# A change to a kernel

A Trainium2 kernel in Tile. Each change is traced through the code before it is run; then its result is given, and at the end why.

## The inputs

The reference program's inputs, by name, type and shape:

~~~text
x: float32 [32, 96, 56, 56]
L0_conv_w1: float32 [576, 96, 1, 1]
L0_conv_g1: float32 [576]
L0_conv_b1: float32 [576]
L0_conv_m1: float32 [576]
L0_conv_v1: float32 [576]
L0_conv_w2: float32 [576, 1, 3, 3]
L0_conv_g2: float32 [576]
L0_conv_b2: float32 [576]
L0_conv_m2: float32 [576]
L0_conv_v2: float32 [576]
L0_conv_se_w1: float32 [24, 576, 1, 1]
L0_conv_se_b1: float32 [24]
L0_conv_se_w2: float32 [576, 24, 1, 1]
L0_conv_se_b2: float32 [576]
L0_conv_w3: float32 [96, 576, 1, 1]
L0_conv_g3: float32 [96]
L0_conv_b3: float32 [96]
L0_conv_m3: float32 [96]
L0_conv_v3: float32 [96]
L1_conv_ln_g: float32 [2, 96]
L1_conv_ln_b: float32 [2, 96]
L1_conv_in_w: float32 [2, 96, 384]
L1_conv_conv_w: float32 [2, 192, 4]
L1_conv_conv_b: float32 [2, 192]
L1_conv_xproj_w: float32 [2, 192, 38]
L1_conv_dt_w: float32 [2, 6, 192]
L1_conv_dt_b: float32 [2, 192]
L1_conv_A_log: float32 [2, 192, 16]
L1_conv_Dp: float32 [2, 192]
L1_conv_out_w: float32 [2, 192, 96]
L1_conv_gp_w: float32 [96, 96]
L1_conv_gp_b: float32 [96]
L1_conv_fus_w: float32 [96, 192]
L1_conv_fus_b: float32 [96]
L1_conv_bn_g: float32 [96]
L1_conv_bn_b: float32 [96]
~~~

## The kernel

This version passes the check below. Parts that the changes do not touch are left out, as marked.

~~~python
import math
from contextlib import ExitStack
import numpy as np
import concourse.bass as bass
import concourse.tile as tile
from concourse import bass_isa, mybir
from concourse._compat import with_exitstack
from concourse.masks import make_identity
F32 = mybir.dt.float32
AF = mybir.ActivationFunctionType
ALU = mybir.AluOpType
AX = mybir.AxisListType
PSUM = bass.MemoryType.PSUM
DRAM = bass.MemoryType.DRAM
EPS = 1e-5
B, C, H, W = 32, 96, 56, 56
L = H * W
HID, RED = 576, 24
NCT = 5
CTP = [128, 128, 128, 128, 64]
NL, NS, DIN, RANK, KC = 2, 16, 192, 6, 4
LC = 784
HB = LC // 2
LP = 512
NQ = L // LC
RB = HB // W
DG = 8
DB, SN = 32, 4
SG = NS // SN
NB = DIN // 64
NT = 2 * NB * SG
TK = 112
NK = LC // TK
ROUND = 12582912.0
PE_TILES = (0, 1)
FOLD = NCT - 1
SEEN = [(ct, r) for ct in PE_TILES for r in range(4)] + [(ct, 0) for ct in range(NCT) if ct not in PE_TILES]
NSEE = len(SEEN)
G1, B1, M1, V1, G2, B2, M2, V2, SEB2, TAP = 0, 1, 2, 3, 4, 5, 6, 7, 8, 9
NHP = TAP + 9
G3, B3, M3, V3, GPB, FUSB, BNG, BNB, LNG, LNB = 0, 1, 2, 3, 4, 5, 6, 7, 8, 10
NCP = 12
@with_exitstack
def conv_mamba_kernel(ctx, tc, a, out):
    nc = tc.nc
    v, s, g, pe, sp = nc.vector, nc.scalar, nc.gpsimd, nc.tensor, nc.sync
    const = ctx.enter_context(tc.tile_pool(name="const", bufs=1))
    dram = ctx.enter_context(tc.tile_pool(name="dram", bufs=1, space=DRAM))
    def halves(ap):
        return ap.rearrange("p (a l) -> p a l", a=2)
    x1d = [out[b] for b in range(B)]
    pred = [dram.tile([C, L], F32, name=f"pred{b}", tag=f"pred{b}") for b in range(B)]
    def load(name, shape):
        t = const.tile(list(shape), F32, name=name, tag=name)
        sp.dma_start(t, a[name])
        return t
    cp = load("cp", [C, NCP])
    epsc = const.tile([128, 1], F32, name="epsc", tag="epsc")
# ... lines 59 to 61 left out
    g2 = const.tile([C, B], F32, name="g2", tag="g2")
    stats = const.tile([C, 2, B * NQ * 2], F32, name="stats", tag="stats")
    pivot = const.tile([C, 1], F32, name="pivot", tag="pivot")
    def bn_fold(pool, gam, bet, mean, var, p, n, name):
        inv = pool.tile([p, n], F32, name=f"inv{name}", tag=f"inv{name}")
        sh = pool.tile([p, n], F32, name=f"sh{name}", tag=f"sh{name}")
        s.activation(inv, var, AF.Sqrt, bias=epsc[:p])
        v.reciprocal(inv, inv)
        v.tensor_mul(inv, inv, gam)
        v.tensor_mul(sh, mean, inv)
        v.tensor_sub(sh, bet, sh)
        return inv, sh
    with ExitStack() as ph:
        wts = ph.enter_context(tc.tile_pool(name="l0w", bufs=1))
        small = ph.enter_context(tc.tile_pool(name="l0s", bufs=2))
        xin = ph.enter_context(tc.tile_pool(name="l0x", bufs=3))
        hp3 = ph.enter_context(tc.tile_pool(name="l0hp", bufs=1))
        hid = ph.enter_context(tc.tile_pool(name="l0h", bufs=13))
        xo = ph.enter_context(tc.tile_pool(name="l0o", bufs=2))
        dps = ph.enter_context(tc.tile_pool(name="l0d", bufs=4, space=PSUM))
        mm = ph.enter_context(tc.tile_pool(name="mm", bufs=2, space=PSUM))
        def banks(name):
            return mm.tile([128, 2, 512], F32, name=name, tag="mm")
        def loadw(name, shape):
            t = wts.tile(list(shape), F32, name=name, tag=name)
            sp.dma_start(t, a[name])
            return t
        def wtile(name, shape):
            return wts.tile(list(shape), F32, name=name, tag=name)
        NPER = 3 + C + RED
# ... lines 92 to 99 left out
        def fake_quant(w, p, shape, name):
            mx = small.tile([p, 1], F32, name=f"mx{name}", tag=f"mx{name}", bufs=1)
            sc = small.tile([p, 1], F32, name=f"sc{name}", tag=f"sc{name}", bufs=1)
            rs = small.tile([p, 1], F32, name=f"rs{name}", tag=f"rs{name}", bufs=1)
            q = small.tile([p, *shape], F32, name=f"q{name}", tag=f"q{name}", bufs=1)
# ... lines 105 to 114 left out
        xs, maps, h2s, pools, se = {}, {}, {}, {}, {}
        def load_x(b):
            if b < B:
                xs[b] = xin.tile([C, L], F32, name=f"x{b}", tag="x")
                sp.dma_start(xs[b], a["x"][b])
# ... lines 120 to 129 left out
        turn = wtile("turn", [128, NSEE, NPER])
# ... lines 131 to 141 left out
        def folded(name, t):
            to = wtile(name, [128, t.shape[-1]])
            for h in range(2):
                sp.dma_start(to[h * 64 : h * 64 + 64], t[:64])
            return to
# ... lines 147 to 158 left out
        diag = wtile("diag", [128, len(PE_TILES), 9, 32])
# ... lines 160 to 162 left out
        NHB = 3
        hpad = []
        for i in range(NHB):
            t = hp3.tile([128, H + 2, W + 2], F32, name=f"hpad{i}", tag=f"hpad{i}")
            v.memset(t, 0.0)
            hpad.append(t)
        hfold = hp3.tile([128, H // 2 + 2, W + 2], F32, name="hfold", tag="hfold")
# ... lines 170 to 210 left out
        def h2(b, ct, half):
            t = h2s[b, ct, half] = hid.tile([128, 4, HB], F32, name=f"h2_{b}_{ct}_{half}", tag="h2")
            return t
        def pooled(b, ct, r, half):
            if b not in pools:
                pools[b] = small.tile([128, 2, NSEE], F32, name=f"pool{b}", tag="pool", bufs=3)
            return pools[b][:, half, SEEN.index((ct, r)) : SEEN.index((ct, r)) + 1]
        def taps_pe(b, ct, half):
# ... lines 219 to 221 left out
            ps = [dps.tile([128, 512], F32, name=f"dw_{b}_{ct}_{half}_{r}", tag="dw") for r in range(4)]
# ... lines 223 to 233 left out
            for r in range(4):
# ... lines 235 to 237 left out
                )
        def taps_dve(b, ct, half, ts):
            if not 0 <= b < B:
                return
# ... lines 242 to 245 left out
            for t in ts:
# ... lines 247 to 252 left out
                else:
                    v.scalar_tensor_tensor(acc, src, tap, acc, ALU.mult, ALU.add)
        def taps_fold(b, ts):
            if not 0 <= b < B:
                return
# ... lines 258 to 267 left out
        def silu_dve(b, ct, half):
            if not 0 <= b < B:
                return
            e = SEEN.index((ct, 0))
            t = h2s[b, ct, half]
            s.activation(t, t, AF.Silu, bias=tsh[:, e], scale=tinv[:, e], accum_out=pooled(b, ct, 0, half))
        def squeeze(b):
            if not 0 <= b < B:
                return
            d = se[b] = {}
            hsum = d["hsum"] = small.tile([128, NSEE], F32, name=f"hsum{b}", tag="hsum")
            pool = pools.pop(b)
            v.tensor_add(hsum[:, : NSEE - 1], pool[:, 0, : NSEE - 1], pool[:, 1, : NSEE - 1])
            v.tensor_copy(hsum[:, NSEE - 1 :], pool[:, 0, NSEE - 1 :])
        def excite1(b):
            if not 0 <= b < B:
                return
            d = se[b]
            p1 = banks(f"se1_{b}")
            for e in range(NSEE):
                pe.matmul(p1[:RED, 0, 0:1], tsew1[:, e, :], d["hsum"][:, e : e + 1], start=e == 0, stop=e == NSEE - 1)
            s1 = d["s1"] = small.tile([RED, 1], F32, name=f"s1_{b}", tag="s1")
            s.activation(s1, p1[:RED, 0, 0:1], AF.Silu, bias=seb1, scale=1.0 / L)
        def excite2(b):
            if not 0 <= b < B:
                return
            d = se[b]
            p2 = banks(f"se2_{b}")
            for e in range(NSEE):
                pe.matmul(p2[:, 0, e : e + 1], tsew2[:, e, :], d["s1"], start=True, stop=True)
            gate = d["gate"] = small.tile([128, NSEE], F32, name=f"gate{b}", tag="gate")
            v.tensor_add(gate, tseb.rearrange("p e o -> p (e o)"), p2[:, 0, :NSEE])
            s.activation(gate, gate, AF.Sigmoid)
        def gated_w3(b):
            if not 0 <= b < B:
                return
            w3s = se[b]["w3s"] = small.tile([128, NSEE, C], F32, name=f"w3s{b}", tag="w3s", bufs=1)
            v.tensor_mul(w3s, tw3, se[b]["gate"].unsqueeze(2).to_broadcast([128, NSEE, C]))
            se[b]["xsum"] = small.tile([C, NQ], F32, name=f"xsum{b}", tag="xsum")
        def project(b, half):
            if not 0 <= b < B:
                return
            w3s = se[b]["w3s"]
            for q in (2 * half, 2 * half + 1):
                ps = banks(f"c3_{b}_{q}")
                for k in range(2):
                    r = 2 * (q - 2 * half) + k
                    for ct in range(NCT):
                        e = SEEN.index((ct, r if ct in PE_TILES else 0))
                        p = slice(half * 64, half * 64 + 64) if ct == FOLD else slice(0, 128)
                        h = h2s[b, ct, 0 if ct == FOLD else half]
                        pe.matmul(ps[:C, k, :HB], w3s[p, e, :], h[p, r, :], start=ct == 0, stop=ct == NCT - 1)
                x1 = se[b]["x1", q] = xo.tile([C, LC], F32, name=f"x1_{b}_{q}", tag="x1")
                s.activation(halves(x1), ps[:C, :, :HB], AF.Identity, bias=sh3, scale=inv3)
                g.tensor_add(x1, x1, xs[b][:, q * LC : (q + 1) * LC])
                sp.dma_start(x1d[b][:, q * LC : (q + 1) * LC], x1)
        def sum_x(b, half):
            if not 0 <= b < B:
                return
            for q in (2 * half, 2 * half + 1):
                v.tensor_reduce(se[b]["xsum"][:, q : q + 1], se[b].pop(("x1", q)), AX.X, ALU.add)
            if half == 1:
                xm = se[b]["xm"] = small.tile([C, 1], F32, name=f"xmean{b}", tag="xmean")
                v.tensor_reduce(xm, se[b]["xsum"], AX.X, ALU.add)
        def global_branch(b):
# ... lines 333 to 337 left out
            gp = small.tile([C, 1], F32, name=f"gp{b}", tag="gp")
# ... lines 339 to 381 left out
    with ExitStack() as ph:
        wts = ph.enter_context(tc.tile_pool(name="l1w", bufs=1))
        dpool = ph.enter_context(tc.tile_pool(name="l1da", bufs=2, space=PSUM))
        cpool = ph.enter_context(tc.tile_pool(name="l1c", bufs=1, space=PSUM))
        ypool = ph.enter_context(tc.tile_pool(name="l1y", bufs=1, space=PSUM))
        pp = ph.enter_context(tc.tile_pool(name="l1p", bufs=2, space=PSUM))
        udram = ph.enter_context(tc.tile_pool(name="l1u", bufs=3, space=DRAM))
        init = ExitStack()
        once = init.enter_context(tc.tile_pool(name="l1i", bufs=1))
        def loadw(name, shape, pool=wts, by=sp):
            t = pool.tile(list(shape), F32, name=name, tag=name)
            by.dma_start(t, a[name])
            return t
        def bank(name):
            return pp.tile([128, 512], F32, name=name, tag="p")
        def wt(shape, tag, bufs, n):
            return work.tile(shape, F32, name=f"{tag}_{n}", tag=tag, bufs=bufs)
        cen = loadw("cen", [C, C])
        mean1 = loadw("mean1", [C, 1])
        inw = loadw("inw", [C, NL, 2 * DIN], once)
        oww = loadw("outw", [C, NL, 2, C], once)
        dpc = loadw("dp", [C, NL, 2, KC + 3], once)
        eye = wts.tile([128, 128], F32, name="eye", tag="eye")
        make_identity(nc, eye)
        rel = wts.tile([128, DB], F32, name="rel", tag="rel")
        v.tensor_reduce(rel, eye.rearrange("p (m s) -> p m s", s=SN), AX.X, ALU.add)
        def pieces():
            for k, c, o, hc, c0 in ((0, 64, 0, 0, 0), (1, DB, 0, 0, 64), (1, DB, DB, 1, 0), (2, 64, 0, 1, DB)):
                for h in range(2):
                    yield slice(h * 64 + o, h * 64 + o + c), k, h, slice(c0, c0 + c), hc
        outw = wts.tile([128, NL, NB, C], F32, name="outw", tag="outwb")
        dp = wts.tile([128, NL, NB, 2], F32, name="dp", tag="dpb")
        for to, k, h, src, hc in pieces():
            sp.dma_start(outw[to, :, k, :], a["outw"][src, :, hc, :])
            s.dma_start(dp[to, :, k, :], a["dp"][src, :, hc, KC + 1 : KC + 3])
        araw = loadw("acol", [128, NL, NT], once, s)
        move = once.tile([128, SG, DG, SN], F32, name="move", tag="move")
        v.tensor_copy(move, eye.rearrange("p (j s d) -> p j d s", j=SG, s=SN))
        acol = wts.tile([128, SG, NL, 2 * NB], F32, name="acol", tag="acolb")
        ps = bank("acol")
        for j in range(SG):
            for m in range(DB // DG):
                pe.matmul(
                    ps[m * 32 : m * 32 + 32, j * NL * 2 * NB : (j + 1) * NL * 2 * NB], move[:, j].rearrange("p d s -> p (d s)"),
                    araw[:, :, m :: DB // DG], start=True, stop=True,
                )
        s.activation(acol, ps[:, : SG * NL * 2 * NB].rearrange("p (j i t) -> p j i t", j=SG, i=NL), AF.Exp)
        v.tensor_scalar(acol, acol, -1.0, None, ALU.mult)
        wz = wts.tile([C + 1, NL, DIN], F32, name="wz", tag="wz")
        wx = wts.tile([C + 1, NL, KC, DIN], F32, name="wx", tag="wx")
        lnb = once.tile([C, NL, C + 1], F32, name="lnb", tag="lnb")
        v.memset(lnb, 0.0)
        inx = once.tile([C + 1, NL, DIN], F32, name="inx", tag="inx")
# ... lines 435 to 455 left out
        wbc = wts.tile([128, NL, NB, 64], F32, name="wbc", tag="wbc")
        g.memset(wbc, 0.0)
        wd = wts.tile([128, NL, NB, 64], F32, name="wd", tag="wd")
        g.memset(wd, 0.0)
        dd = wts.tile([128, NL, NB, 64], F32, name="dd", tag="dd")
        for to, k, h, src, hc in pieces():
# ... lines 462 to 467 left out
        outt = once.tile([C, DIN], F32, name="outt", tag="outt")
# ... lines 469 to 477 left out
        for k in range(NB):
            ps = bank(f"wf_{k}")
            for h in range(2):
                r = slice(h * 64, h * 64 + 64)
                pe.matmul(ps[r, :C], outt[:, k * 64 : k * 64 + 64], fusw[:, 0, :], start=True, stop=True)
            v.tensor_copy(outw[:, NL - 1, k, :], ps[:, :C])
        state = [wts.tile([128, NT], F32, name=f"state{i}", tag=f"state{i}") for i in range(NL)]
        xn = wts.tile([C + 1, KC - 1 + LC], F32, name="xn", tag="xn")
        g.memset(xn[C : C + 1, :], 1.0)
        tails = [wts.tile([C + 1, KC - 1], F32, name=f"tail{i}", tag=f"tail{i}") for i in range(NL)]
        init.close()
        work = ph.enter_context(tc.tile_pool(name="l1", bufs=1))
        MAIN = "natural_log_exp_and_others"
        nch = B * NQ
        TURNS = (range(NK - NK // 2), range(NK - NK // 2, NK))
        units = [(0, 0), (1, 0)]
        for c in range(2, nch):
            units += [(c, 0), (c - 2, 1)]
        units += [(nch - 2, 1), (nch - 1, 1)]
        data = [{} for _ in units]
        seqs = {}
        def through(t, func):
            s.activation(t, t, func)
            s.preload_act_table_set(MAIN)
        both = [slice(h * 64, h * 64 + 64) for h in range(2)]
        def cols(h):
            return slice(h * HB, h * HB + HB)
        def prepare(n):
            c, i = units[n]
            b, q = divmod(c, NQ)
            d = data[n]
            def load():
                if i == 0:
                    seqs[c, 0] = wt([C, LC], "seq0", 3, n)
                    sp.dma_start(seqs[c, 0], x1d[b][:, q * LC : (q + 1) * LC])
            def center(h):
                ps = d["cen", h] = bank(f"cen_{n}_{h}")
                pe.matmul(ps[:C, :HB], cen, seqs[c, i][:, cols(h)], start=True, stop=True)
            def square(h):
                if h == 0:
                    d["sq"] = wt([C, LC], "sq", 1, n)
                s.activation(d["sq"][:, cols(h)], d["cen", h][:C, :HB], AF.Square)
            def variance():
                ps = d["var"] = bank(f"var_{n}")
                for k in range(NK):
                    pe.matmul(ps[:TK, k : k + 1], d["sq"][:, k * TK : (k + 1) * TK], mean1, start=True, stop=True)
            def root():
                va = d["va"] = wt([TK, NK], "va", 1, n)
                rs = d["rs"] = d["var"][:TK, 16 : 16 + NK]
                s.activation(va, d["var"][:TK, :NK], AF.Identity, bias=epsc[:TK])
                s.activation(rs, va, AF.Ln)
                s.activation(rs, rs, AF.Exp, scale=-0.5)
                if q > 0:
                    s.copy(xn[:, : KC - 1], tails[i])
            def newton(step):
                va, rs = d["va"], d["rs"]
                if step == 0:
                    d["nw"] = wt([TK, NK], "nw", 1, n)
                    v.scalar_tensor_tensor(d["nw"], rs, -0.5, va, ALU.mult, ALU.mult)
                if step == 1:
                    v.tensor_mul(d["nw"], d["nw"], rs)
                if step == 2:
                    to = wt([TK, NK], "rs", 1, n)
                    v.scalar_tensor_tensor(to, d["nw"], 1.5, rs, ALU.add, ALU.mult)
                    d["rs"] = to
                    if q == 0:
                        g.memset(xn[:, : KC - 1], 0.0)
            def turn(m):
                ps = d["ct", m] = bank(f"ct_{n}_{m}")
                for k in TURNS[m]:
                    o = (k - TURNS[m][0]) * C
                    pe.matmul(ps[:TK, o : o + C], seqs[c, i][:, k * TK : (k + 1) * TK], cen, start=True, stop=True)
            def normalise(m):
                if m == 0:
                    d["xt"] = wt([TK, NK, C], "xt", 1, n)
                for k in TURNS[m]:
                    o = (k - TURNS[m][0]) * C
                    s.activation(d["xt"][:, k, :], d["ct", m][:TK, o : o + C], AF.Copy, scale=d["rs"][:, k : k + 1])
            def turn_back(h):
                ps = d["xn", h] = bank(f"xn_{n}_{h}")
                for k in range(NK):
                    lo, hi = max(k * TK, h * HB), min((k + 1) * TK, h * HB + HB)
                    if lo < hi:
                        pe.matmul(
                            ps[:C, lo - h * HB : hi - h * HB], d["xt"][:, k, :],
                            eye[:TK, lo - k * TK : hi - k * TK], start=True, stop=True,
                        )
            def normal(h):
                to = xn[:C, KC - 1 + h * HB : KC - 1 + h * HB + HB]
                s.copy(to, d["xn", h][:C, :HB])
            def trail():
                if q + 1 < NQ:
                    s.copy(tails[i], xn[:, LC:])
            def conv(k, taps):
                if taps[0] == 0:
                    d["xs", k] = bank(f"xs_{n}_{k}")
                for o in taps:
                    for h in range(2):
                        pe.matmul(
                            d["xs", k][h * 64 : h * 64 + 64, :HB], wx[:, i, o, k * 64 : k * 64 + 64],
                            xn[:, o + h * HB : o + h * HB + HB], start=o == 0, stop=o == KC - 1,
                        )
            def keep(tag, bufs, ps, k):
                if k == 0:
                    d[tag] = wt([128, NB, HB], tag, bufs, n)
                if tag == "dl":
                    s.activation(d[tag][:, k, :], d[ps, k][:, :HB], AF.Identity, bias=dp[:, i, k, 0:1])
                else:
                    s.copy(d[tag][:, k, :], d[ps, k][:, :HB])
            def gate(k):
                ps = d["zp", k] = bank(f"z_{n}_{k}")
                for h in range(2):
                    pe.matmul(
                        ps[h * 64 : h * 64 + 64, :HB], wz[:, i, k * 64 : k * 64 + 64],
                        xn[:, KC - 1 + h * HB : KC - 1 + h * HB + HB], start=True, stop=True,
                    )
            def project_bc():
                ps = d["bcp"] = bank(f"bc_{n}")
                for k in range(NB):
                    for r in both:
                        pe.matmul(ps[r, :HB], wbc[r, i, k], d["xc"][r, k, :], start=k == 0, stop=k == NB - 1)
            def store_bc():
                bc = d["bcs"] = wt([128, HB], "bcs", 1, n)
                s.copy(bc, d["bcp"][:, :HB])
                d["bc"] = udram.tile([2 * NS, LC], F32, name=f"bcd_{n}", tag="bcd")
                for h in range(2):
                    sp.dma_start(d["bc"][:, cols(h)], bc[h * 64 : h * 64 + 2 * NS, :])
            def project_dt(k):
                ps = d["dtp", k] = bank(f"dt_{n}_{k}")
                for r in both:
                    pe.matmul(ps[r, :HB], wd[r, i, k, :], d["bcs"][r, :], start=True, stop=True)
            def spread(tag, t, ks):
                if tag not in d:
                    d[tag] = udram.tile([DIN, LC], F32, name=f"{tag}d_{n}", tag=f"{tag}d")
                for h in range(2):
                    to = d[tag][:, cols(h)].rearrange("(k m) l -> m k l", k=NB)
                    sp.dma_start(to[:, ks], t[h * 64 : h * 64 + 64, ks])
            def softplus():
                through(d["dl"], AF.Softplus)
                spread("delta", d["dl"], slice(0, NB))
            def bring_x(k):
                d["up", k] = bank(f"up_{n}_{k}")
                s.copy(d["up", k][:, :HB], d["xc"][:, k])
            def input_u(k):
                if k == NB - 1:
                    d["us"] = wt([128, NB, HB], "us", 1, n)
                    g.tensor_mul(d["us"][:, k], d["dl"][:, k], d["xc"][:, k])
                    return
                v.tensor_mul(d["us"][:, k], d["dl"][:, k], d["up", k][:, :HB])
                spread("u", d["us"], slice(0, 1) if k == 0 else slice(1, NB))
            late, then = (9, 4) if n in (3, len(units) - 1) else (0, 0)
            steps = [(-4, load)]
            for h in range(2):
                steps += [(-1 + h + late, lambda h=h: center(h)), (-1 + 1 + h + late, lambda h=h: square(h))]
            steps += [(-1 + 2 + late, variance), (-1 + 3 + late, root), *[(t + late, lambda m=m: newton(m)) for m, t in enumerate((2, 2, 3))]]
            for h in range(2):
                steps += [(7 + h + then, lambda h=h: turn(h)), (8 + h + then, lambda h=h: normalise(h))]
                steps += [(9 + h + then, lambda h=h: turn_back(h)), (10 + h + then, lambda h=h: normal(h))]
            steps += [(11 + 3 + then, trail)]
            for k in range(NB):
                t = (12, 14, 16)[k] + then
                steps += [(t, lambda k=k: conv(k, (0, 1))), (t + 1, lambda k=k: conv(k, (2, 3)))]
                steps += [((14, 16, 18)[k] + then, lambda k=k: keep("xc", 3, "xs", k))]
            steps += [(18.5 + then, lambda: through(d["xc"], AF.Silu)), (20 + then, project_bc), (21 + then, store_bc)]
            for k in range(NB):
                steps += [((17, 19, 21)[k] + then, lambda k=k: gate(k)), ((18, 20, 22)[k] + then, lambda k=k: keep("z", 3, "zp", k))]
                steps += [((22, 22, 23)[k] + then, lambda k=k: project_dt(k)), ((23, 23, 24)[k] + then, lambda k=k: keep("dl", 1, "dtp", k))]
            steps += [(26.5 + then, lambda: through(d["z"], AF.Silu)), (34.5 + then, softplus), (35 + then, lambda: input_u(NB - 1))]
            steps += [(34 + then, lambda: bring_x(0)), (36 + then, lambda: input_u(0))]
            steps += [(38 + then, lambda: bring_x(1)), (39 + then, lambda: input_u(1))]
            return steps
        def finish(n):
            c, i = units[n]
            b, q = divmod(c, NQ)
            d = data[n]
            def project(k):
                if k is None:
                    old = seqs.pop((c, i))
                    through = eye[:C, :C] if i + 1 < NL else fusw[:, 0, :]
                    for h in range(2):
                        d["o", h] = bank(f"o_{n}_{h}")
                        pe.matmul(d["o", h][:C, :HB], through, old[:, cols(h)], start=True, stop=False)
                    return
                for h in range(2):
                    r = slice(h * 64, h * 64 + 64)
                    pe.matmul(d["o", h][:C, :HB], outw[r, i, k, :], d["z"][r, k, :], start=False, stop=k == NB - 1)
            def store(h):
                if i + 1 < NL:
                    if h == 0:
                        seqs[c, i + 1] = wt([C, LC], f"seq{i + 1}", 3, n)
                    s.copy(seqs[c, i + 1][:, cols(h)], d["o", h][:C, :HB])
                    return
                if h == 0:
                    d["pre"] = wt([C, LC], "pre", 1, n)
                at = 2 * c + h
                s.activation(
                    d["pre"][:, cols(h)], d["o", h][:C, :HB], AF.Identity, bias=g2[:, b : b + 1],
                    accum_out=stats[:, 0, at : at + 1],
                )
                if at == 0:
                    s.activation(pivot, stats[:, 0, 0:1], AF.Copy, scale=-1.0 / HB)
                squares = wt([C, HB], "squares", 1, at)
                s.activation(squares, d["pre"][:, cols(h)], AF.Square, bias=pivot, accum_out=stats[:, 1, at : at + 1])
            def count():
                if i + 1 == NL:
                    sp.dma_start(pred[b][:, q * LC : (q + 1) * LC], d["pre"])
                data[n] = {}
            return [
                (4, lambda: [project(k) for k in (None, 0, 1)]), (5, lambda: project(2)),
                (6, lambda: store(0)), (7, lambda: store(1)), (8, count),
            ]
        LAG = 5
        def place(t):
            k, r = divmod(t, 2 * SG)
            return k, r // 2, r % 2
        def fetch(at, tags):
            n, t = divmod(at, NT)
            if not 0 <= n < len(units):
                return
            k, j, p = place(t)
            d = data[n]
            for tag in tags:
                if tag in ("delta", "u"):
                    if j == 0:
                        if p == 0:
                            d[tag, k] = wt([128, 2, LC], f"{tag}b", 2, f"{n}_{t}")
                        to = d[tag, k][:, p, :]
                        c0 = DB * (2 * k + p)
                        sp.dma_start(to, d[tag][c0 : c0 + DB, :].unsqueeze(1).to_broadcast([DB, SN, LC]))
                elif k == 0 and p == 0:
                    to = d[tag, j] = wt([128, LC], tag, 4 if tag == "B" else 5, f"{n}_{t}")
                    c0 = "BC".index(tag) * NS + j * SN
                    sp.dma_start(to, d["bc"][c0 : c0 + SN, :].unsqueeze(0).to_broadcast([DB, SN, LC]))
        das, bxs, hhs, hcs, cps, yps = {}, {}, {}, {}, {}, {}
        def decay(at):
            n, t = divmod(at, NT)
            i, d = units[n][1], data[n]
            k, j, p = place(t)
            das[at] = dpool.tile([128, 2 * 512], F32, name=f"da_{at}", tag="da")
            s.activation(das[at][:, :LC], d["delta", k][:, p, :], AF.Exp, scale=acol[:, j, i, 2 * k + p : 2 * k + p + 1])
        def bring(at):
            n, t = divmod(at, NT)
            k, j, p = place(t)
            if p == 1:
                cps[at] = cpool.tile([128, LP], F32, name=f"cp_{at}", tag="cp")
                s.copy(cps[at], data[n]["C", j][:, :LP])
        def beside(x):
            return x.unsqueeze(1).to_broadcast([128, 2, x.shape[-1]])
        def inject(at):
            n, t = divmod(at, NT)
            k, j, p = place(t)
            if p == 0:
                bx = wt([128, 2, LC], "bx", 3, at)
                g.tensor_mul(bx, data[n]["u", k], beside(data[n]["B", j]))
                for p in range(2):
                    bxs[at + p] = bx[:, p, :]
        def scan(at):
            n, t = divmod(at, NT)
            (c, i), d = units[n], data[n]
            k, j, p = place(t)
            if p == 0:
                hhs[at] = wt([128, 2, LC], "hh", 3, at)
                hcs[at] = wt([128, 2, LC], "hc", 4, at)
            v.tensor_tensor_scan(
                hhs[at - p][:, p, :], das.pop(at)[:, :LC], bxs.pop(at), state[i][:, t : t + 1] if c % NQ else 0.0,
                ALU.mult, ALU.add,
            )
        def product(at):
            if place(at % NT)[2] == 1:
                v.tensor_mul(hcs[at - 1][:, :, :LP], hhs[at - 1][:, :, :LP], beside(cps.pop(at)))
        def rest(at):
            n, t = divmod(at, NT)
            k, j, p = place(t)
            if p == 1:
                g.tensor_mul(hcs[at - 1][:, :, LP:], hhs[at - 1][:, :, LP:], beside(data[n]["C", j][:, LP:]))
        def save(at):
            n, t = divmod(at, NT)
            c, i = units[n]
            if place(t)[2] == 1:
                hh = hhs.pop(at - 1)
                if c % NQ + 1 < NQ:
                    s.copy(state[i][:, t - 1 : t + 1], hh[:, :, LC - 1])
        def reduce(at):
            n, t = divmod(at, NT)
            i, d = units[n][1], data[n]
            k, j, p = place(t)
            if p == 0:
                return
            if j == 0:
                yps[k] = ypool.tile([128, 512], F32, name=f"y_{n}_{k}", tag="y")
                for r in both:
                    pe.matmul(yps[k][r, :HB], dd[r, i, k, :], d["xc"][r, k, :], start=True, stop=False, skip_group_check=True)
            hc = hcs.pop(at - 1)
            for h in range(2):
                for p in range(2):
                    r0 = h * 64 + p * DB
                    pe.matmul(
                        yps[k][r0 : r0 + DB, :HB], rel, hc[:, p, h * HB : h * HB + HB],
                        start=False, stop=j == SG - 1, skip_group_check=True,
                    )
        def gated(at):
            n, t = divmod(at, NT)
            k, j, p = place(t)
            if j == SG - 1 and p == 1:
                d = data[n]
                v.tensor_mul(d["z"][:, k, :], d["z"][:, k, :], yps.pop(k)[:, :HB])
        total = len(units) * NT
        todo, early = {}, {}
        for n in reversed(range(len(units))):
            for t, step in prepare(n):
                (todo if t % 1 == 0 else early).setdefault((n - 2) * NT + math.ceil(t), []).append(step)
            for t, step in finish(n):
                todo.setdefault((n + 1) * NT + t, []).append(step)
        s.preload_act_table_set(MAIN)
        with tc.manual_schedule():
            for at in range(min(todo), total + NT):
                if 0 <= at + 4 < total:
                    inject(at + 4)
                if 0 <= at + 1 < total:
                    decay(at + 1)
                if 0 <= at < total:
                    bring(at)
                for step in early.get(at, ()):
                    step()
                if 0 <= at - LAG - 1 < total:
                    gated(at - LAG - 1)
                if 0 <= at < total:
                    scan(at)
                if 0 <= at - 1 < total:
                    product(at - 1)
                if 0 <= at - 2 < total:
                    save(at - 2)
                if 0 <= at < total:
                    rest(at)
                if 0 <= at - LAG < total:
                    reduce(at - LAG)
                for step in todo.get(at, ()):
                    step()
                fetch(at + 8, ("delta", "u", "C"))
                fetch(at + 9, ("B",))
    with ExitStack() as ph:
        last = ph.enter_context(tc.tile_pool(name="last", bufs=6))
        one = ph.enter_context(tc.tile_pool(name="last1", bufs=1))
        mv = one.tile([C, 2], F32, name="mv", tag="mv")
        off = one.tile([C, 1], F32, name="off", tag="off")
# ... lines 823 to 828 left out
        for b in range(B):
            pre = last.tile([C, L], F32, name=f"lp{b}", tag="lp")
# ... lines 831 to 836 left out
    l1 = {k[len("L1_conv_"):]: x for k, x in f.items() if k.startswith("L1_conv_")}
    def tiles(x):
        x = x.reshape(HID, -1)
        x = np.concatenate([x, np.zeros((NCT * 128 - HID, x.shape[1]), x.dtype)])
        return x.reshape(NCT, 128, -1).transpose(1, 0, 2)
# ... lines 842 to 844 left out
    at = np.arange(128)
# ... lines 846 to 872 left out
def kernel(**inputs):
# ... lines 874 to 877 left out
    for name, x in _layout(inputs).items():
        arrays[f"in_{name}_dram"] = x
        aps[name] = nc.dram_tensor(f"in_{name}_dram", x.shape, mybir.dt.from_np(x.dtype), kind="ExternalInput").ap()
    out = nc.dram_tensor("out_0_dram", (B, C, L), F32, kind="ExternalOutput").ap()
# ... lines 882 to 886 left out
~~~

## The check

Each version is built for the chip and then run in the instruction-level simulator with its race detector on. The run must end, and the outputs must be finite and agree with the reference within bounds. A version can fail by a data race, a semaphore race, a deadlock, NaN or inf, wrong values, a read of memory that it has not written, or a refusal by the build. The simulator fills memory that was never written with NaN and refuses most reads of bytes that still belong to an earlier tile. Tile gives a tile its slot at its first write; tiles of one tag take their slots in the order in which the code first writes them, while other ready work may be reordered; a deadlock over slots is found when the kernel is built. The race detector takes semaphore waits and drains, with what follows from them, as order. Queue order serves between TensorE's matmuls and transposes, except in the row-tile case below; on another engine it does not order a compute instruction's write after an earlier compute instruction's read, whatever the distance. It also counts as data races, when nothing orders them, two engines on one PSUM bank and 32-partition quadrant, reads included; two matmuls from different row tiles of one tiling mode into one bank and quadrant; and two Pool instructions in which different Q7 cores both read or both write the same 16 partitions, the cores being counted from each operand's start partition. A wait on an engine's compute instruction covers its earlier compute instructions. Most reads of SBUF or PSUM bytes last written under another tensor's name are refused, padding included.

## Change 1, to the kernel above

~~~diff
--- before.py
+++ after.py
@@ -21,7 +21,7 @@
 NL, NS, DIN, RANK, KC = 2, 16, 192, 6, 4
 LC = 784
 HB = LC // 2
-LP = 512
+LP = 400
 NQ = L // LC
 RB = HB // W
 DG = 8
@@ -32,6 +32,11 @@
 TK = 112
 NK = LC // TK
 ROUND = 12582912.0
+PEJ = 0
+TB = 120
+TOFF, TCOL, TSZ = (0, 120, 211, 301), (0, 120, 211, 302), (120, 91, 91, 91)
+TW = TCOL[-1] + TSZ[-1]
+TR = 8 * TW
 PE_TILES = (0, 1)
 FOLD = NCT - 1
 SEEN = [(ct, r) for ct in PE_TILES for r in range(4)] + [(ct, 0) for ct in range(NCT) if ct not in PE_TILES]
@@ -404,7 +409,11 @@
         eye = wts.tile([128, 128], F32, name="eye", tag="eye")
         make_identity(nc, eye)
         rel = wts.tile([128, DB], F32, name="rel", tag="rel")
-        v.tensor_reduce(rel, eye.rearrange("p (m s) -> p m s", s=SN), AX.X, ALU.add)
+        v.tensor_reduce(rel, eye.rearrange("p (s m) -> p m s", s=SN), AX.X, ALU.add)
+        bsel = wts.tile([128, 2, SN], F32, name="bsel", tag="bsel")
+        for h in range(2):
+            c0 = h * 64 + PEJ * SN
+            v.tensor_copy(bsel[:, h, :], eye[:, c0 : c0 + SN])
         def pieces():
             for k, c, o, hc, c0 in ((0, 64, 0, 0, 0), (1, DB, 0, 0, 64), (1, DB, DB, 1, 0), (2, 64, 0, 1, DB)):
                 for h in range(2):
@@ -415,16 +424,20 @@
             sp.dma_start(outw[to, :, k, :], a["outw"][src, :, hc, :])
             s.dma_start(dp[to, :, k, :], a["dp"][src, :, hc, KC + 1 : KC + 3])
         araw = loadw("acol", [128, NL, NT], once, s)
-        move = once.tile([128, SG, DG, SN], F32, name="move", tag="move")
-        v.tensor_copy(move, eye.rearrange("p (j s d) -> p j d s", j=SG, s=SN))
+        pick = once.tile([128, NS, 2 * DB - DG], F32, name="pick", tag="pick")
+        v.memset(pick, 0.0)
+        v.tensor_copy(pick[:, :, DB - DG : DB], eye.rearrange("p (s d) -> p s d", s=NS))
         acol = wts.tile([128, SG, NL, 2 * NB], F32, name="acol", tag="acolb")
         ps = bank("acol")
+        na = DB // DG
         for j in range(SG):
-            for m in range(DB // DG):
-                pe.matmul(
-                    ps[m * 32 : m * 32 + 32, j * NL * 2 * NB : (j + 1) * NL * 2 * NB], move[:, j].rearrange("p d s -> p (d s)"),
-                    araw[:, :, m :: DB // DG], start=True, stop=True,
-                )
+            for sg in range(SN):
+                for m in range(na):
+                    pe.matmul(
+                        ps[sg * DB : sg * DB + DB, j * NL * 2 * NB : (j + 1) * NL * 2 * NB],
+                        pick[:, j * SN + sg, (na - 1 - m) * DG : (na - 1 - m) * DG + DB],
+                        araw[:, :, m::na], start=m == 0, stop=m == na - 1, skip_group_check=True,
+                    )
         s.activation(acol, ps[:, : SG * NL * 2 * NB].rearrange("p (j i t) -> p j i t", j=SG, i=NL), AF.Exp)
         v.tensor_scalar(acol, acol, -1.0, None, ALU.mult)
         wz = wts.tile([C + 1, NL, DIN], F32, name="wz", tag="wz")
@@ -484,20 +497,28 @@
         state = [wts.tile([128, NT], F32, name=f"state{i}", tag=f"state{i}") for i in range(NL)]
         xn = wts.tile([C + 1, KC - 1 + LC], F32, name="xn", tag="xn")
         g.memset(xn[C : C + 1, :], 1.0)
+        none = once.tile([TB, TR + 2], F32, name="none", tag="none")
+        v.memset(none, 0.0)
+        zdram = ph.enter_context(tc.tile_pool(name="l1z", bufs=1, space=DRAM))
+        bdiag = [zdram.tile([TB * (TR + 2)], F32, name=f"bdiag{i}", tag=f"bdiag{i}") for i in range(2)]
+        for t in bdiag:
+            sp.dma_start(t.rearrange("(p r) -> p r", p=TB), none)
         tails = [wts.tile([C + 1, KC - 1], F32, name=f"tail{i}", tag=f"tail{i}") for i in range(NL)]
         init.close()
         work = ph.enter_context(tc.tile_pool(name="l1", bufs=1))
         MAIN = "natural_log_exp_and_others"
         nch = B * NQ
         TURNS = (range(NK - NK // 2), range(NK - NK // 2, NK))
-        units = [(0, 0), (1, 0)]
-        for c in range(2, nch):
-            units += [(c, 0), (c - 2, 1)]
-        units += [(nch - 2, 1), (nch - 1, 1)]
+        BACK = 3
+        units = [(c, 0) for c in range(BACK)]
+        for c in range(BACK, nch):
+            units += [(c, 0), (c - BACK, 1)]
+        units += [(c, 1) for c in range(nch - BACK, nch)]
         data = [{} for _ in units]
         seqs = {}
-        def through(t, func):
-            s.activation(t, t, func)
+        def through(ts, func):
+            for t in ts:
+                s.activation(t, t, func)
             s.preload_act_table_set(MAIN)
         both = [slice(h * 64, h * 64 + 64) for h in range(2)]
         def cols(h):
@@ -508,7 +529,7 @@
             d = data[n]
             def load():
                 if i == 0:
-                    seqs[c, 0] = wt([C, LC], "seq0", 3, n)
+                    seqs[c, 0] = wt([C, LC], "seq0", 2, n)
                     sp.dma_start(seqs[c, 0], x1d[b][:, q * LC : (q + 1) * LC])
             def center(h):
                 ps = d["cen", h] = bank(f"cen_{n}_{h}")
@@ -612,9 +633,39 @@
                 for h in range(2):
                     to = d[tag][:, cols(h)].rearrange("(k m) l -> m k l", k=NB)
                     sp.dma_start(to[:, ks], t[h * 64 : h * 64 + 64, ks])
+            def turn_b():
+                ps = d["bt"] = bank(f"bt_{n}")
+                for b in range(4):
+                    pe.matmul(
+                        ps[: TSZ[b], b * 2 * SN : (b + 1) * 2 * SN], d["bcs"][:, TOFF[b] : TOFF[b] + TSZ[b]],
+                        bsel.rearrange("p h s -> p (h s)"), start=True, stop=True,
+                    )
+            def diagonal():
+                bt = wt([TB, 4, 2, SN], "bt", 1, n)
+                ps = d["bt"][:, : 8 * SN].rearrange("p (b h s) -> p b h s", b=4, h=2)
+                z = TSZ[-1]
+                s.copy(bt[:, 0], ps[:TB, 0])
+                s.copy(bt[:z, 1:], ps[:z, 1:])
+                to = bdiag[n % 2].rearrange("(p r) -> p r", p=TB)[:, :TR].rearrange("p (e h x) -> p e h x", e=2, h=2)
+                for h in range(2):
+                    sp.dma_start(to[:, :, h, :2], bt[:, 0, h].rearrange("p (e s) -> p e s", e=2))
+                    for e in range(2):
+                        sp.dma_start(
+                            to[:z, e, h, 2 * TSZ[0] :].rearrange("p (b y) -> p b y", b=3)[:, :, :2],
+                            bt[:z, 1:, h, 2 * e : 2 * e + 2],
+                        )
+            def turn_u(k):
+                ps = d["utp", k] = bank(f"ut_{n}_{k}")
+                for b in range(4):
+                    pe.transpose(ps[: TSZ[b], b * 128 : b * 128 + 128], d["us"][:, k, TOFF[b] : TOFF[b] + TSZ[b]], eye)
+            def keep_u(k):
+                ut = d["ut", k] = wt([TB, 4, 2, 64], "ut", 3, f"{n}_{k}")
+                ps = d["utp", k].rearrange("p (b h m) -> p b h m", b=4, h=2)
+                z = TSZ[-1]
+                s.copy(ut[:, 0], ps[:TB, 0])
+                s.copy(ut[:z, 1:], ps[:z, 1:])
             def softplus():
-                through(d["dl"], AF.Softplus)
-                spread("delta", d["dl"], slice(0, NB))
+                through([d["dl"]], AF.Softplus)
             def bring_x(k):
                 d["up", k] = bank(f"up_{n}_{k}")
                 s.copy(d["up", k][:, :HB], d["xc"][:, k])
@@ -625,27 +676,28 @@
                     return
                 v.tensor_mul(d["us"][:, k], d["dl"][:, k], d["up", k][:, :HB])
                 spread("u", d["us"], slice(0, 1) if k == 0 else slice(1, NB))
-            late, then = (9, 4) if n in (3, len(units) - 1) else (0, 0)
-            steps = [(-4, load)]
+            steps = [(-14, load)]
             for h in range(2):
-                steps += [(-1 + h + late, lambda h=h: center(h)), (-1 + 1 + h + late, lambda h=h: square(h))]
-            steps += [(-1 + 2 + late, variance), (-1 + 3 + late, root), *[(t + late, lambda m=m: newton(m)) for m, t in enumerate((2, 2, 3))]]
-            for h in range(2):
-                steps += [(7 + h + then, lambda h=h: turn(h)), (8 + h + then, lambda h=h: normalise(h))]
-                steps += [(9 + h + then, lambda h=h: turn_back(h)), (10 + h + then, lambda h=h: normal(h))]
-            steps += [(11 + 3 + then, trail)]
+                steps += [(-10.4 + h, lambda h=h: center(h)), (-9.8 + h, lambda h=h: square(h))]
+            steps += [(-6.4, variance), (-5.8, root), *[(t, lambda m=m: newton(m)) for m, t in enumerate((-5.4, -5.3, -4.9))]]
+            for m in range(2):
+                steps += [(-4.5 + m, lambda m=m: turn(m)), (-3.9 + m, lambda m=m: normalise(m))]
+                steps += [(-2.5 + m, lambda m=m: turn_back(m)), (-1.9 + m, lambda m=m: normal(m))]
+            steps += [(-0.7, trail)]
             for k in range(NB):
-                t = (12, 14, 16)[k] + then
-                steps += [(t, lambda k=k: conv(k, (0, 1))), (t + 1, lambda k=k: conv(k, (2, 3)))]
-                steps += [((14, 16, 18)[k] + then, lambda k=k: keep("xc", 3, "xs", k))]
-            steps += [(18.5 + then, lambda: through(d["xc"], AF.Silu)), (20 + then, project_bc), (21 + then, store_bc)]
+                for taps, t in ((((0, 1), 1.5), ((2, 3), 2.5)), (((0,), 2.6), ((1,), 3.5), ((2, 3), 4.5)), (((0, 1), 9.5), ((2, 3), 10.5)))[k]:
+                    steps += [(t, lambda k=k, taps=taps: conv(k, taps))]
+                steps += [((3.1, 5.1, 11.1)[k], lambda k=k: keep("xc", 3, "xs", k))]
+                steps += [((11.5, 12.5, 13.5)[k], lambda k=k: gate(k)), ((12.2, 13.1, 14.1)[k], lambda k=k: keep("z", 3, "zp", k))]
+            steps += [(17.5, project_bc), (18.1, store_bc), (18.5, turn_b), (19.1, diagonal)]
             for k in range(NB):
-                steps += [((17, 19, 21)[k] + then, lambda k=k: gate(k)), ((18, 20, 22)[k] + then, lambda k=k: keep("z", 3, "zp", k))]
-                steps += [((22, 22, 23)[k] + then, lambda k=k: project_dt(k)), ((23, 23, 24)[k] + then, lambda k=k: keep("dl", 1, "dtp", k))]
-            steps += [(26.5 + then, lambda: through(d["z"], AF.Silu)), (34.5 + then, softplus), (35 + then, lambda: input_u(NB - 1))]
-            steps += [(34 + then, lambda: bring_x(0)), (36 + then, lambda: input_u(0))]
-            steps += [(38 + then, lambda: bring_x(1)), (39 + then, lambda: input_u(1))]
-            return steps
+                steps += [(19.6 + k, lambda k=k: project_dt(k)), (20.2 + k, lambda k=k: keep("dl", 1, "dtp", k))]
+                steps += [((38.6, 46.6, 52.6)[k], lambda k=k: turn_u(k)), ((39.2, 47.2, 53.05)[k], lambda k=k: keep_u(k))]
+            steps += [(32.1, lambda: spread("delta", d["dl"], slice(0, NB))), (33.0, lambda: input_u(NB - 1))]
+            steps += [(33.6, lambda: bring_x(0)), (34.1, lambda: input_u(0))]
+            steps += [(35.2, lambda: bring_x(1)), (36.1, lambda: input_u(1))]
+            bursts = [(15, lambda: through([d["xc"], d["z"]], AF.Silu)), (31, softplus)]
+            return steps, bursts
         def finish(n):
             c, i = units[n]
             b, q = divmod(c, NQ)
@@ -664,7 +716,7 @@
             def store(h):
                 if i + 1 < NL:
                     if h == 0:
-                        seqs[c, i + 1] = wt([C, LC], f"seq{i + 1}", 3, n)
+                        seqs[c, i + 1] = wt([C, LC], f"seq{i + 1}", 4, n)
                     s.copy(seqs[c, i + 1][:, cols(h)], d["o", h][:C, :HB])
                     return
                 if h == 0:
@@ -676,17 +728,16 @@
                 )
                 if at == 0:
                     s.activation(pivot, stats[:, 0, 0:1], AF.Copy, scale=-1.0 / HB)
-                squares = wt([C, HB], "squares", 1, at)
-                s.activation(squares, d["pre"][:, cols(h)], AF.Square, bias=pivot, accum_out=stats[:, 1, at : at + 1])
+                s.activation(d["o", h][:C, :HB], d["pre"][:, cols(h)], AF.Square, bias=pivot, accum_out=stats[:, 1, at : at + 1])
             def count():
                 if i + 1 == NL:
                     sp.dma_start(pred[b][:, q * LC : (q + 1) * LC], d["pre"])
                 data[n] = {}
             return [
-                (4, lambda: [project(k) for k in (None, 0, 1)]), (5, lambda: project(2)),
-                (6, lambda: store(0)), (7, lambda: store(1)), (8, count),
+                (5.5, lambda: [project(k) for k in (None, 0, 1)]), (6.5, lambda: project(2)),
+                (7.1, lambda: store(0)), (8.1, lambda: store(1)), (9, count),
             ]
-        LAG = 5
+        LAG = 4
         def place(t):
             k, r = divmod(t, 2 * SG)
             return k, r // 2, r % 2
@@ -703,18 +754,45 @@
                             d[tag, k] = wt([128, 2, LC], f"{tag}b", 2, f"{n}_{t}")
                         to = d[tag, k][:, p, :]
                         c0 = DB * (2 * k + p)
-                        sp.dma_start(to, d[tag][c0 : c0 + DB, :].unsqueeze(1).to_broadcast([DB, SN, LC]))
-                elif k == 0 and p == 0:
-                    to = d[tag, j] = wt([128, LC], tag, 4 if tag == "B" else 5, f"{n}_{t}")
+                        sp.dma_start(to, d[tag][c0 : c0 + DB, :].unsqueeze(0).to_broadcast([SN, DB, LC]))
+                elif tag == "diag":
+                    if t == 0:
+                        to = d["diag"] = wt([TB, TR], "diag", 1, n)
+                        sp.dma_start(to, bdiag[n % 2][: TB * TR].rearrange("(p r) -> p r", p=TB))
+                elif k == 0 and p == 0 and (tag, j) != ("B", PEJ):
+                    to = d[tag, j] = wt([128, LC], tag, 3 if tag == "B" else 4, f"{n}_{t}")
                     c0 = "BC".index(tag) * NS + j * SN
-                    sp.dma_start(to, d["bc"][c0 : c0 + SN, :].unsqueeze(0).to_broadcast([DB, SN, LC]))
+                    sp.dma_start(to, d["bc"][c0 : c0 + SN, :].unsqueeze(1).to_broadcast([SN, DB, LC]))
         das, bxs, hhs, hcs, cps, yps = {}, {}, {}, {}, {}, {}
+        def by_pe(at):
+            return place(at % NT)[1] == PEJ
+        def lend(at):
+            if by_pe(at) and at % 2 == 0:
+                to = wt([128, 2, LC], "bx", 3, at)
+                for p in range(2):
+                    das[at + p] = to[:, p, :]
         def decay(at):
             n, t = divmod(at, NT)
             i, d = units[n][1], data[n]
             k, j, p = place(t)
-            das[at] = dpool.tile([128, 2 * 512], F32, name=f"da_{at}", tag="da")
-            s.activation(das[at][:, :LC], d["delta", k][:, p, :], AF.Exp, scale=acol[:, j, i, 2 * k + p : 2 * k + p + 1])
+            if not by_pe(at):
+                das[at] = dpool.tile([128, 2 * 512], F32, name=f"da_{at}", tag="da")[:, :LC]
+            s.activation(das[at], d["delta", k][:, p, :], AF.Exp, scale=acol[:, j, i, 2 * k + p : 2 * k + p + 1])
+        def fill(at):
+            n, t = divmod(at, NT)
+            d = data[n]
+            k, j, p = place(t)
+            ps = dpool.tile([128, 2 * 512], F32, name=f"bp_{at}", tag="da")
+            bxs[at] = ps[:, :LC]
+            dg = d["diag"].rearrange("p (e h x s) -> p e h x s", e=2, h=2, s=2)
+            for h in range(2):
+                for b in range(4):
+                    z, o, x = TSZ[b], h * HB + TOFF[b], TCOL[b]
+                    for sg in range(SN):
+                        pe.matmul(
+                            ps[sg * DB : sg * DB + DB, o : o + z], d["ut", k][:z, b, h, p * DB : p * DB + DB],
+                            dg[:z, sg // 2, h, x : x + z, sg % 2], start=True, stop=True, skip_group_check=True,
+                        )
         def bring(at):
             n, t = divmod(at, NT)
             k, j, p = place(t)
@@ -726,7 +804,7 @@
         def inject(at):
             n, t = divmod(at, NT)
             k, j, p = place(t)
-            if p == 0:
+            if p == 0 and j != PEJ:
                 bx = wt([128, 2, LC], "bx", 3, at)
                 g.tensor_mul(bx, data[n]["u", k], beside(data[n]["B", j]))
                 for p in range(2):
@@ -737,9 +815,8 @@
             k, j, p = place(t)
             if p == 0:
                 hhs[at] = wt([128, 2, LC], "hh", 3, at)
-                hcs[at] = wt([128, 2, LC], "hc", 4, at)
             v.tensor_tensor_scan(
-                hhs[at - p][:, p, :], das.pop(at)[:, :LC], bxs.pop(at), state[i][:, t : t + 1] if c % NQ else 0.0,
+                hhs[at - p][:, p, :], das.pop(at), bxs.pop(at), state[i][:, t : t + 1] if c % NQ else 0.0,
                 ALU.mult, ALU.add,
             )
         def product(at):
@@ -749,6 +826,7 @@
             n, t = divmod(at, NT)
             k, j, p = place(t)
             if p == 1:
+                hcs[at - 1] = wt([128, 2, LC], "hc", 3, at)
                 g.tensor_mul(hcs[at - 1][:, :, LP:], hhs[at - 1][:, :, LP:], beside(data[n]["C", j][:, LP:]))
         def save(at):
             n, t = divmod(at, NT)
@@ -783,18 +861,32 @@
                 v.tensor_mul(d["z"][:, k, :], d["z"][:, k, :], yps.pop(k)[:, :HB])
         total = len(units) * NT
         todo, early = {}, {}
-        for n in reversed(range(len(units))):
-            for t, step in prepare(n):
-                (todo if t % 1 == 0 else early).setdefault((n - 2) * NT + math.ceil(t), []).append(step)
+        for n in range(len(units)):
+            steps, bursts = prepare(n)
+            for t, step in steps:
+                todo.setdefault((n - 2) * NT + math.floor(t), []).append((t % 1, step))
+            for t, step in bursts:
+                early.setdefault((n - 2) * NT + t, []).append(step)
             for t, step in finish(n):
-                todo.setdefault((n + 1) * NT + t, []).append(step)
+                todo.setdefault((n + 1) * NT + math.floor(t), []).append((t % 1, step))
+        for items in todo.values():
+            items.sort(key=lambda x: x[0])
+        def ahead(at):
+            return (2, 1) if at % NT == 0 else (4, 3)
         s.preload_act_table_set(MAIN)
         with tc.manual_schedule():
             for at in range(min(todo), total + NT):
+                for m in (2, 4):
+                    if 0 <= at + m < total and by_pe(at + m) and (at + m) % 2 == 0 and ahead(at + m)[0] == m:
+                        lend(at + m)
                 if 0 <= at + 4 < total:
                     inject(at + 4)
-                if 0 <= at + 1 < total:
+                if 0 <= at + 1 < total and not by_pe(at + 1):
                     decay(at + 1)
+                for x in range(at, at + 5):
+                    pair = x // 2 * 2
+                    if 0 <= x < total and by_pe(x) and pair - ahead(pair)[x - pair] == at:
+                        decay(x)
                 if 0 <= at < total:
                     bring(at)
                 for step in early.get(at, ()):
@@ -809,12 +901,17 @@
                     save(at - 2)
                 if 0 <= at < total:
                     rest(at)
+                if 0 <= at + 1 < total and by_pe(at + 1):
+                    fill(at + 1)
                 if 0 <= at - LAG < total:
                     reduce(at - LAG)
-                for step in todo.get(at, ()):
+                for _, step in todo.get(at, ()):
                     step()
-                fetch(at + 8, ("delta", "u", "C"))
+                fetch(at + 9, ("delta",))
+                fetch(at + 8, ("u",))
                 fetch(at + 9, ("B",))
+                fetch(at + 5, ("C",))
+                fetch(at + 7, ("diag",))
     with ExitStack() as ph:
         last = ph.enter_context(tc.tile_pool(name="last", bufs=6))
         one = ph.enter_context(tc.tile_pool(name="last1", bufs=1))
~~~

### Trace

1. Hunks in order.
- `LP` 512 to 400; new `PEJ`, `TB`, `TOFF`, `TCOL`, `TSZ`, with `TW`=302+91=393 and `TR`=3144.
- `rel` regrouped as `(s m)`; `bsel` added; `move` replaced by `pick`, with accumulating `acol` matmuls.
- `none` in pool `once`; two DRAM tiles `bdiag`.
- `BACK = 3` changes `units`; `through` takes a list.
- `seq0` goes from 3 slots to 2 and its load from -4 to -14; `seq1` from 3 to 4.
- New `turn_b`, `diagonal`, `turn_u`, `keep_u`, and a new timetable for `prepare` and `finish`; `squares` becomes a write into bank `o`.
- `LAG` 4; `fetch` with swapped broadcasts, `diag`, B 3, C 4.
- `lend`, `fill`, `decay`; tag `bx` shared; `hc` 3 slots, allocated in `rest`.
- `todo` sorted by fraction; driver loop extended.

2. Constants. `TOFF` 0,120,211,301 with sizes 120,91,91,91 covers 0..391, with column 301 computed twice. In `fill`, h=1 starts at 392: 392..511, then 512 onwards, so no matmul crosses the 512-column bank edge. The duplicate column is written twice with `start=True`, which overwrites with the same value. K is 120 or 91 from partition 0, beyond a 64-row tile, so all use the full row tile; the outputs sit at partitions 32·sg. Closed.

3. Does `bdiag` give diagonals? Writes use pitch 3146 and reads `TB * TR` use pitch 3144, so row p moves right by 2p. The block (e,h) is 786 wide; `[..., :2]` lands on x=p, s=0..1. For b≥1, 2·120=240 leaves 546=3·182, so the starts are 120, 211, 302, equal to `TCOL`. The largest address is 119·3146+2358+1=376733, below 377280. Unwritten places hold the zeros from `none`. sg=2e+s matches `sg // 2`, `sg % 2`. Closed by the index arithmetic.

4. New partition order. `rel` now sums over s at p=s·32+m. `delta` and `u` broadcast as `[SN, DB, LC]` and B, C as `unsqueeze(1)`, all s-major. `pick` slides an 8-wide identity so that block m lands at rows m·8..m·8+7 of each 32, and the others add zero. This is consistent.

5. Operands. In the j=0 scan, `das` is the lent SBUF tile and `bxs` is PSUM; in the others it is the reverse. The Trainium skill's PSUM page allows VectorE one PSUM tensor input, and each scan has one. `rest` and `inject` on Pool use SBUF only. `turn_u` writes 4·128=512 columns, one bank.

6. Tags `bx`, `da`, `hc`. For pair P≡0 mod 24, at P-2 `inject(P+2)` writes first and `decay(P)` after it; pair P-2 is still live, which makes three. For pair 8, written at step 4, pairs 4 and 6 are live, again three. `da` holds at and at+1, two. `hc` is written at P+1 and reduced at P+5, where `rest` comes before `reduce`: P, P+2, P+4, three. `diag` with one slot: the last `fill` of the previous unit (t=17) is issued at 24n-8 and the fetch at 24n-7. All fit.

7. Bank tag `p`, 2 slots, phases mod 24 (write to last read):
xs0 1.5–3.1, xs1 2.6–5.1, ut2 4.6–5.05, o0 5.5–7.1, o1 5.5–8.1, xs2 9.5–11.1, up0 9.6–10.1, up1 11.2–12.1, zp0 11.5–12.2, zp1 12.5–13.1, zp2 13.5–14.1, cen0 13.6–14.2, cen1 and ut0 14.6–15.2, bcp 17.5–18.1, var 17.6–19.1, bt 18.5–19.1, ct0 19.5–20.1 beside dtp0 19.6–20.2, ct1 beside dtp1, xn0 beside dtp2, xn1 beside ut1.
At most two are ever live. Closed.

8. `seq1`, 4 slots. The units begin (0,0),(1,0),(2,0),(3,0),(0,1),(4,0),(1,1). First writes for c=0..4 come at 31, 55, 79, 103, 151; c=0 is released by unit 4's `project` at 5·24+5=125. The fifth comes after that. Fits.

9. `seq0`, 2 slots: do they suffice too? The tile is written by `sp.dma_start(seqs[c, 0], ...)` at (n-2)·24-14. Its last reader is `old = seqs.pop((c, i))` in `project(None)`, at (n+1)·24+5. In the steady part, i=0 units are 48 steps apart: loads at L and L+48, and the third at L+96, while the first is released near L+91. Two suffice there.
At the start the i=0 units are 24 apart. Loads: n=0 at -62, n=1 at -38, n=2 at -14, n=3 at 10. Unit 0's tile is read last at 24+5=29, unit 1's at 53. So the load of unit 2 at -14 finds both slots held and needs the matmul at step 29.

10. Can that matmul run first? In code order, `manual_schedule` puts the load on the `sp` queue at -14. Behind it stand unit 0's `spread("u", ...)` at -14 (t=34.1 and 36.1, after the load in order or later) and its `fetch` DMAs of `delta` at -9, `u` at -8, `C` at -5. Unit 0's scans, its `reduce` and thereby the PE queue before `project` need them. The load waits on `project(0)`, and `project(0)` waits on DMAs behind the load.
Would reordering help? The bank `o_0_0` has tag `p`, and `cen_2_0` of the same tag is written earlier, at -10.4 in the timetable; tiles of one tag are first written in code order. `center(0)` of unit 2 reads `seqs[2, 0]`, the blocked load. So `o_0_0` follows `cen_2_0`, which follows the load, which follows the read that writes `o_0_0`. The cycle stands either way.

11. Remaining places. The `Square` now overwrites `d["o", h]` after its `Identity` read, on ScalarE both times; `pre` lies between them as a dependency. Space: `work` adds up to 189,408 bytes, `l1w` to 19,360 and `const` to 3,456, some 212,200 against about 208 KiB. With lines left out this is close, and no overflow is shown. The omitted `_layout` and lines 435–477 are not judged.

12. Weighing. Indices, banks, operands and the other tags close. The one fault is the first three loads of `seq0` with two slots: unit 2's load waits for unit 0's final projection, which waits for work behind that load. It does not depend on timing and would be found when slots are given at build. The tight space sum is the lesser possibility. The forecast is a deadlock over the `seq0` slots.

Verdict before the run: it deadlocks (chance of passing: 5 in 100).

### Result

The version deadlocked.

~~~text
DeadlockException: Deadlock detected!
Tile seq0_2_28269 (needed by I-28270, InstDMACopy from kernel.py::533) is waiting for a slot of tag 'seq0' of pool 'l1' (bufs=2); all of that tag's slots are held by seq0_0_28034, seq0_1_28117.
If the tiles on a line above must be live at the same time, raise bufs= for their tag or give some of them another tag.
  line 979, in kernel: with tile.TileContext(nc) as tc:
~~~

## Trying a fix

Steps 9 and 10 found this: `seq0_0_28034` and `seq0_1_28117` hold both slots (bufs=2), and `seq0_2_28269` is unit 2's load at -14. Step 12's narrow space forbids more slots, so `seq0` and `seq1` share their six; unit 3's load at 10 needs a fourth early slot.

~~~diff
--- before.py
+++ after.py
@@ -530,5 +530,5 @@
             def load():
                 if i == 0:
-                    seqs[c, 0] = wt([C, LC], "seq0", 2, n)
+                    seqs[c, 0] = wt([C, LC], "seq", 6, f"0_{n}")
                     sp.dma_start(seqs[c, 0], x1d[b][:, q * LC : (q + 1) * LC])
             def center(h):
@@ -717,5 +717,5 @@
                 if i + 1 < NL:
                     if h == 0:
-                        seqs[c, i + 1] = wt([C, LC], f"seq{i + 1}", 4, n)
+                        seqs[c, i + 1] = wt([C, LC], "seq", 6, f"{i + 1}_{n}")
                     s.copy(seqs[c, i + 1][:, cols(h)], d["o", h][:C, :HB])
                     return
~~~

Four input tiles are live at step 10. The count then stays at five or less until the load at 106 makes six, as later loads at 154 and 202 do; each sixth write follows enough releases in code order. Space stays at six slots of 3,136 bytes. The names stay distinct. The remaining risk is the close space total or another fault behind this one, since the new timetable has never run to its end. Chance of passing: 80 in 100.

The patched version passed the check.

The run confirms that the patched version builds and passes; it was not run on a chip. The shared tag cures the fault and gives up the separate budgets for inputs and outputs. "Step 12's narrow space forbids more slots" says too much: the sum is step 11's, and it leans on left-out lines.

## Why change 1 failed

The rule that decides the case is the one the message states: a tile waits while all slots of its tag are held. It turns into a deadlock when every read that could free a slot needs work that data or a fixed order, such as that of `manual_schedule`, holds behind the waiting write.

The kernel first printed was protected by 3 `seq0` slots with loads at -52, -28 and -4, and by its order of units: the fourth load, for (3,0), came at 44, after the release at 28.

On a chip. The build stops while the instructions are being ordered, so no program exists and nothing reaches a chip.

The trace in hindsight. Steps 9 and 10 decided it; the message confirms the holders, not the two routes of the cycle. Step 10 gives -14 for both of unit 0's `spread("u", ...)` calls; the one of t=36.1 falls at -12, which is still behind the load. Step 12 speaks of the first three loads, though the load at 10 that step 9 lists would also come before the release at 29. Step 8's 31, 55, 79, 103, 151 and 125 recount. Step 11's space doubt is settled by the patched version, which keeps six slots of the same size in all and builds. `_layout` and lines 435–477 stay unjudged.

To carry over. When a change raises the lead of one kind of unit or cuts a tag's slots, count the live tiles over the opening units as well as the steady part: each load's step against the step of the last read that frees a slot. Then check whether that read needs anything issued behind the load.
